# A change to a kernel

A Trainium2 kernel in Tile. Each change is traced through the code before it is run; then its result is given, and at the end why.

## The inputs

From the reference program:

~~~python
kernel_name = 'mk_cond_resid_d2_seqx_r2_135c8f'
~~~

The reference program's inputs, by name, type and shape:

~~~text
x: float32 [64, 128, 2048]
itok_B_0_15: int32 [64]
itok_B_78_3631: int32 [64]
L0_cond_weights: float32 [16, 128, 128]
L1_cond_log_dt: float32 [128]
L1_cond_C: float32 [128, 64, 2]
L1_cond_log_A_real: float32 [128, 64]
L1_cond_A_imag: float32 [128, 64]
L1_cond_D: float32 [128]
~~~

## The kernel

This version passes the check below. Lines that stand in the diff are not repeated here, as marked.

~~~python
import math
from contextlib import ExitStack
import numpy as np
import concourse.bass as bass
import concourse.tile as tile
from concourse import mybir
from concourse._compat import with_exitstack
from concourse.masks import make_identity
F32 = mybir.dt.float32
I32 = mybir.dt.int32
AF = mybir.ActivationFunctionType
ALU = mybir.AluOpType
PSUM = bass.MemoryType.PSUM
DRAM = bass.MemoryType.DRAM
P = 128
MAGIC = 12582912.0
MAGIC12 = 3072.0
TWO_PI = 6.283185
INV_2PI = 1.0 / (2.0 * math.pi)
INV_2PI_HI = round(INV_2PI * 2**14) / 2**14
INV_2PI_LO = INV_2PI - INV_2PI_HI
# ... lines 22 to 206 stand in the diff
    tc: tile.TileContext,
    x: bass.AP,
    cond: bass.AP,
    length: bass.AP,
    weights: bass.AP,
    log_dt: bass.AP,
    c_in: bass.AP,
    log_a_real: bass.AP,
    a_imag: bass.AP,
    d_in: bass.AP,
# ... lines 217 to 237 stand in the diff
    s0 = ctx.enter_context(tc.tile_pool(name="s0", bufs=6))
    dram = ctx.enter_context(tc.tile_pool(name="dram", bufs=1, space=DRAM))
    psp = ctx.enter_context(tc.tile_pool(name="psp", bufs=1, space=PSUM))
    scr = [dram.tile([P, C, HL], F32, tag=f"scr{s}", name=f"scr{s}") for s in range(NS)]
    kpad = dram.tile([C, KP], F32, tag="kpad", name="kpad")
    carry = dram.tile([NP, P, 2, B], F32, tag="carry", name="carry")
    w1d = dram.tile([S * C, C], F32, tag="w1d", name="w1d")
    rowid = const.tile([P, B], I32, tag="rowid", name="rowid")
    ident = const.tile([P, P], F32, tag="ident", name="ident")
    ptab = const.tile([P, NPAR, NP], F32, tag="ptab", name="ptab")
# ... lines 248 to 258 stand in the diff
        nc.sync.dma_start(xbs[s, n], src.rearrange("b c t -> c b t"))
    def weigh(s, b):
        w1s[s, b] = s0.tile([P, C], F32, tag="w1", name=f"w1_{s}_{b}")
# ... lines 262 to 410 stand in the diff
    NI = NS * NG
    def seg(i):
        return divmod(i, NG)
    def load(i):
        s, g = seg(i)
        xs[i] = big.tile([P, CG, HL], F32, tag="x", name=f"x_{i}")
        nc.sync.dma_start(xs[i], scr[s][:, g * CG : (g + 1) * CG, :])
    def weights_of(i):
        s, g = seg(i)
        tts[i] = s1.tile([P, CG, Q], F32, tag="tt", name=f"tt_{i}")
        row = kpad[g * CG : (g + 1) * CG, :]
        nc.gpsimd.dma_start(tts[i], bass.AP(row.tensor, row.offset, [[1, P], [KP, CG], [1, Q]]))
        pb = psp.tile([P, GP, 2, P], F32, tag="tr", name=f"pb_{i}", bufs=2)
        for d in range(GP):
            pair = g * GP + d
            for part in range(2):
# ... lines 427 to 439 stand in the diff
        first = ss[i][:, :, :, 0, 0, :]
        if s == 0:
            nc.gpsimd.memset(first, 0.0)
        else:
# ... lines 444 to 450 stand in the diff
            for c in range(2):
# ... lines 452 to 458 stand in the diff
        def times(row, new, src, own, d):
            pair = g * GP + d
            factor = ptab[:, row, pair : pair + 1]
            nc.vector.scalar_tensor_tensor(new[:, d, 0:2], src, factor, own[:, d, 0:2], ALU.mult, ALU.add)
        for m in range(max(lo, 1 if s == 0 else 0), min(hi, NQ if s < NS - 1 else NQ - 1)):
            f, k = divmod(m, KK)
            old, own = st[:, :, :, k, f, :], st[:, :, :, k + 1, f, :]
            new = st[:, :, :, 0, 1, :] if m == KK - 1 else own
            for d in range(GP):
                times(LR, new, old[:, d, 0:2], own, d)
                if d == 0:
                    nc.vector.tensor_scalar(old[:, :, 2], old[:, :, 0], -1.0, None, ALU.mult)
            for d in range(GP):
                times(LI, new, old[:, d, 1:3], new, d)
    def carry_on(i):
        s, g = seg(i)
# ... lines 475 to 488 stand in the diff
        pair = g * GP + d
        st = ss[i]
        e = es[pair // TP]
        for k in range(KK):
            for part in range(2):
                for c in range(2):
                    nc.tensor.matmul(
                        ys[i, d][:, c, k, :],
                        st[half[c], d, part, k, :, :].rearrange("p f b -> p (f b)"),
                        e[half[c], pair % TP, part, 0:Q],
                        start=False,
                        stop=(part == 1),
                        skip_group_check=True,
# ... lines 502 to 508 stand in the diff
    def store(i):
        s, g = seg(i)
        for f in range(2):
            t0 = s * SL + f * HL
            nc.sync.dma_start(out[:, g * CG : (g + 1) * CG, t0 : t0 + HL], xs[i][half[f]])
        del xs[i]
# ... lines 515 to 524 stand in the diff
            project(s, b, q, psp.tile([P, BK], F32, tag="tr", name=f"p0_{s}_{b}_{q}", bufs=2))
            done += 1
    def prepare(n):
        nonlocal begun, told
        while begun < min(n + BT * QB, len(pieces)):
            fetch(pieces[begun][0], pieces[begun][1] // BT)
            begun += BT * QB
        while told < min(n, len(pieces)):
            weigh(*pieces[told][:2])
# ... lines 534 to 555 stand in the diff
            scan(i + 1, 0, 2 if seg(i + 1)[0] == 0 else 1)
        for d in range(GP):
            if i >= 0:
                outputs(i, d)
            if nxt and d == 0:
                scan(i + 1, 2, 3) if seg(i + 1)[0] == 0 else scan(i + 1, 1, 2)
        if nxt:
# ... lines 563 to 575 stand in the diff
    "itok_B_78_3631",
    "L0_cond_weights",
    "L1_cond_log_dt",
    "L1_cond_C",
    "L1_cond_log_A_real",
    "L1_cond_A_imag",
    "L1_cond_D",
]
def kernel(**inputs):
    import concourse.bacc as bacc
    from concourse.bass_utils import run_bass_kernel_spmd
    nc = bacc.Bacc("TRN2", target_bir_lowering=False, num_devices=1)
    arrays, args = {}, []
    for name in _INS:
        a = np.ascontiguousarray(inputs[name])
        arrays[f"in_{name}_dram"] = a
        args.append(nc.dram_tensor(f"in_{name}_dram", a.shape, mybir.dt.from_np(a.dtype), kind="ExternalInput").ap())
    shape = arrays["in_x_dram"].shape
    args.append(nc.dram_tensor("out_0_dram", shape, F32, kind="ExternalOutput").ap())
    with tile.TileContext(nc) as tc:
        cond_resid_ssm_kernel(tc, *args)
    r = run_bass_kernel_spmd(nc, [arrays], core_ids=[0])
    return r.results[0]["out_0_dram"]
~~~

## The check

Each version is built for the chip and then run in the instruction-level simulator with its race detector on. The run must end, and the outputs must be finite and agree with the reference within bounds. A version can fail by a data race, a semaphore race, a deadlock, NaN or inf, wrong values, a read of memory that it has not written, or a refusal by the build. The simulator fills memory that was never written with NaN and refuses most reads of bytes that still belong to an earlier tile. Tile gives a tile its slot at its first write; tiles of one tag take their slots in the order in which the code first writes them, while other ready work may be reordered; a deadlock over slots is found when the kernel is built.

## Change 1, to the kernel above

~~~diff
--- before.py
+++ after.py
@@ -22,185 +22,268 @@
 LN2_HI = round(math.log(2.0) * 2**14) / 2**14
 LN2_LO = math.log(2.0) - LN2_HI
 LOG2E = 1.0 / math.log(2.0)
-DRE, FHI, FLO, CR, CI, LR, LI = range(7)
-NPAR = 7
+DRE, FHI, FLO, PHI, AMP, NAMP, LR, LI = range(8)
+NPAR = 8
 Q = 128
-NS = 2
-GP = 2
+SEGS = (1024, 1024)
 TP = 4
-def _frac(nc, t, k):
-    nc.vector.tensor_scalar(k, t, MAGIC, MAGIC, ALU.add, ALU.subtract)
-    nc.vector.tensor_tensor(t, t, k, ALU.subtract)
-def _exp(nc, pool, out, x, n, name):
-    k = pool.tile([P, n], F32, tag=f"{name}_k", name=f"{name}_k")
-    ki = pool.tile([P, n], I32, tag=f"{name}_ki", name=f"{name}_ki")
-    nc.vector.tensor_scalar(x, x, -87.0, 88.0, ALU.max, ALU.min)
-    nc.vector.tensor_scalar(k, x, LOG2E, MAGIC, ALU.mult, ALU.add)
-    nc.vector.tensor_scalar(k, k, MAGIC, None, ALU.subtract)
-    nc.vector.scalar_tensor_tensor(x, k, -LN2_HI, x, ALU.mult, ALU.add)
-    nc.vector.scalar_tensor_tensor(x, k, -LN2_LO, x, ALU.mult, ALU.add)
-    nc.vector.tensor_scalar(out, x, 1.0 / math.factorial(8), 1.0 / math.factorial(7), ALU.mult, ALU.add)
-    for d in range(6, -1, -1):
-        nc.vector.tensor_tensor(out, out, x, ALU.mult)
-        nc.vector.tensor_scalar(out, out, 1.0 / math.factorial(d), None, ALU.add)
-    nc.vector.tensor_scalar(ki, k, 127.0, float(2**23), ALU.add, ALU.mult)
-    nc.vector.tensor_tensor(out, out, ki.bitcast(F32), ALU.mult)
-def _parameters(nc, pool, psp, ptab, wk, ident, log_dt, c_in, log_a_real, a_imag, meanwhile):
-    N = a_imag.shape[1]
-    V = nc.vector
-    def new(name, n=N):
-        return pool.tile([P, n], F32, tag=name, name=name)
-    logs = new("logs", N + 1)
-    nc.scalar.dma_start(logs[:, 0:1], log_dt.rearrange("(h o) -> h o", o=1))
-    nc.scalar.dma_start(logs[:, 1 : N + 1], log_a_real)
-    aim = new("aim")
-    nc.scalar.dma_start(aim, a_imag)
-    cc = pool.tile([P, N, 2], F32, tag="cc", name="cc")
-    nc.scalar.dma_start(cc, c_in)
-    exps = new("exps", N + 1)
-    _exp(nc, pool, exps, logs, N + 1, "xl")
-    dt = exps[:, 0:1]
-    are = new("are")
-    V.tensor_scalar(are, exps[:, 1 : N + 1], -1.0, None, ALU.mult)
-    dre = new("dre")
-    V.tensor_scalar(dre, are, dt, None, ALU.mult)
-    dim = new("dim")
-    V.tensor_scalar(dim, aim, dt, None, ALU.mult)
-    hi, lo, fhi, flo = new("hi"), new("lo"), new("fhi"), new("flo")
-    V.tensor_scalar(lo, dim, 4097.0, None, ALU.mult)
-    V.tensor_tensor(hi, lo, dim, ALU.subtract)
-    V.tensor_tensor(hi, lo, hi, ALU.subtract)
-    V.tensor_tensor(lo, dim, hi, ALU.subtract)
-    V.tensor_scalar(fhi, dim, INV_2PI, MAGIC12, ALU.mult, ALU.add)
-    V.tensor_scalar(fhi, fhi, MAGIC12, None, ALU.subtract)
-    V.scalar_tensor_tensor(flo, hi, INV_2PI_HI, fhi, ALU.mult, ALU.subtract)
-    V.scalar_tensor_tensor(flo, lo, INV_2PI_HI, flo, ALU.mult, ALU.add)
-    V.scalar_tensor_tensor(flo, dim, INV_2PI_LO, flo, ALU.mult, ALU.add)
-    turns = pool.tile([P, 2, 2, N], F32, tag="turns", name="turns")
-    tk = pool.tile([P, 2, 2, N], F32, tag="tk", name="tk")
-    for i, steps in enumerate((1.0, float(Q))):
-        t, k = turns[:, i, 0, :], tk[:, i, 0, :]
-        V.tensor_scalar(t, fhi, steps, None, ALU.mult)
-        _frac(nc, t, k)
-        V.scalar_tensor_tensor(t, flo, steps, t, ALU.mult, ALU.add)
-        _frac(nc, t, k)
-        V.tensor_scalar(turns[:, i, 1, :], t, 0.25, None, ALU.add)
-        _frac(nc, turns[:, i, 1, :], tk[:, i, 1, :])
-    trig = pool.tile([P, 2, 2, N], F32, tag="trig", name="trig")
-    half = new("half")
-    meanwhile()
-    nc.scalar.activation(trig, turns, AF.Sin, scale=TWO_PI)
-    nc.scalar.activation(half, turns[:, 0, 0, :], AF.Sin, scale=TWO_PI / 2)
-    x, em = new("x"), new("em")
-    V.tensor_scalar(x, dre, -32.0, 1.0 / 64, ALU.max, ALU.mult)
-    V.tensor_scalar(em, x, 1.0 / math.factorial(9), 1.0 / math.factorial(8), ALU.mult, ALU.add)
+ATAN = [
+    c / (4 * math.pi)
+    for c in (
+        0.9999993329,
+        -0.3332985605,
+        0.1994653599,
+        -0.1390853351,
+        0.0964200441,
+        -0.0559098861,
+        0.0218612288,
+        -0.0040540580,
+    )
+]
+def _weave(*chains):
+    chains = list(chains)
+    while chains:
+        for chain in list(chains):
+            if chain in chains and next(chain, chain) is chain:
+                chains = [c for c in chains if c is not chain]
+            yield
+def _exp(V, out, x, k, ki):
+    V.tensor_scalar(x, x, -87.0, 88.0, ALU.max, ALU.min)
+    yield
+    V.tensor_scalar(k, x, LOG2E, MAGIC, ALU.mult, ALU.add)
+    yield
+    V.tensor_scalar(k, k, MAGIC, None, ALU.subtract)
+    yield
+    V.scalar_tensor_tensor(x, k, -LN2_HI, x, ALU.mult, ALU.add)
+    yield
+    V.scalar_tensor_tensor(x, k, -LN2_LO, x, ALU.mult, ALU.add)
+    yield
+    V.tensor_scalar(out, x, 1.0 / math.factorial(8), None, ALU.mult)
+    yield
+    V.tensor_scalar(ki, k, 127.0, float(2**23), ALU.add, ALU.mult)
     for d in range(7, 0, -1):
-        V.tensor_tensor(em, em, x, ALU.mult)
-        V.tensor_scalar(em, em, 1.0 / math.factorial(d), None, ALU.add)
-    V.tensor_tensor(em, em, x, ALU.mult)
-    for _ in range(6):
-        V.scalar_tensor_tensor(em, em, 2.0, em, ALU.add, ALU.mult)
-    zr, zi, tmp = new("zr"), new("zi"), new("tmp")
-    V.tensor_tensor(zr, em, trig[:, 0, 1, :], ALU.mult)
-    V.tensor_tensor(half, half, half, ALU.mult)
-    V.scalar_tensor_tensor(zr, half, -2.0, zr, ALU.mult, ALU.add)
-    V.scalar_tensor_tensor(zi, em, 1.0, trig[:, 0, 0, :], ALU.add, ALU.mult)
-    cr, ci = cc[:, :, 0], cc[:, :, 1]
-    nr, ni = new("nr"), new("ni")
-    V.tensor_tensor(nr, cr, zr, ALU.mult)
-    V.tensor_tensor(tmp, ci, zi, ALU.mult)
-    V.tensor_tensor(nr, nr, tmp, ALU.subtract)
-    V.tensor_tensor(ni, cr, zi, ALU.mult)
-    V.tensor_tensor(tmp, ci, zr, ALU.mult)
-    V.tensor_tensor(ni, ni, tmp, ALU.add)
-    big, ar, ai, den = new("big"), new("ar"), new("ai"), new("den")
-    V.tensor_scalar(big, aim, -1.0, None, ALU.mult)
-    V.tensor_tensor(big, big, aim, ALU.max)
-    V.scalar_tensor_tensor(big, are, -1.0, big, ALU.mult, ALU.max)
-    V.reciprocal(big, big)
-    V.tensor_tensor(ar, are, big, ALU.mult)
-    V.tensor_tensor(ai, aim, big, ALU.mult)
-    V.tensor_tensor(den, ar, ar, ALU.mult)
-    V.tensor_tensor(tmp, ai, ai, ALU.mult)
-    V.tensor_tensor(den, den, tmp, ALU.add)
-    V.reciprocal(den, den)
-    V.tensor_tensor(den, den, big, ALU.mult)
-    gr, gi = new("gr"), new("gi")
-    V.tensor_tensor(gr, nr, ar, ALU.mult)
-    V.tensor_tensor(tmp, ni, ai, ALU.mult)
-    V.tensor_tensor(gr, gr, tmp, ALU.add)
-    V.tensor_tensor(gr, gr, den, ALU.mult)
-    V.tensor_tensor(gi, ni, ar, ALU.mult)
-    V.tensor_tensor(tmp, nr, ai, ALU.mult)
-    V.tensor_tensor(gi, gi, tmp, ALU.subtract)
-    V.tensor_tensor(gi, gi, den, ALU.mult)
-    x2, s, r, i2, p, q = new("x2"), new("s"), new("r"), new("i2"), new("p"), new("q")
-    def root(y, x):
-        nc.scalar.activation(y, x, AF.Sqrt)
-        V.tensor_scalar(y, y, 1e-20, None, ALU.max)
-        V.reciprocal(tmp, y)
-        V.tensor_tensor(tmp, tmp, x, ALU.mult)
-        V.tensor_tensor(y, y, tmp, ALU.add)
-        V.tensor_scalar(y, y, 0.5, None, ALU.mult)
-    V.scalar_tensor_tensor(s, gr, -1.0, gr, ALU.mult, ALU.max)
-    V.scalar_tensor_tensor(p, gi, -1.0, gi, ALU.mult, ALU.max)
-    V.tensor_tensor(s, s, p, ALU.max)
-    V.tensor_scalar(s, s, 1e-30, None, ALU.max)
-    V.reciprocal(x2, s)
-    V.tensor_tensor(r, gr, x2, ALU.mult)
-    V.tensor_tensor(i2, gi, x2, ALU.mult)
-    V.tensor_scalar(s, s, 2.0, None, ALU.mult)
-    V.tensor_tensor(p, r, r, ALU.mult)
-    V.tensor_tensor(q, i2, i2, ALU.mult)
-    V.tensor_tensor(p, p, q, ALU.add)
-    root(q, p)
-    V.scalar_tensor_tensor(p, r, -1.0, r, ALU.mult, ALU.max)
-    V.tensor_tensor(x2, q, p, ALU.add)
-    V.tensor_scalar(x2, x2, 0.5, None, ALU.mult)
-    root(p, x2)
-    V.reciprocal(q, p)
-    V.scalar_tensor_tensor(q, q, 0.5, i2, ALU.mult, ALU.mult)
-    root(x2, s)
-    V.tensor_tensor(p, p, x2, ALU.mult)
-    V.tensor_tensor(q, q, x2, ALU.mult)
-    c1r, c1i = new("c1r"), new("c1i")
-    V.tensor_scalar(r, r, 0.0, None, ALU.is_lt)
-    V.tensor_tensor(tmp, q, p, ALU.subtract)
-    V.tensor_tensor(tmp, tmp, r, ALU.mult)
-    V.tensor_tensor(c1r, p, tmp, ALU.add)
-    V.tensor_tensor(c1i, q, tmp, ALU.subtract)
-    mag = pool.tile([P, N], F32, tag="mag2", name="mag2")
-    arg = pool.tile([P, N], F32, tag="arg2", name="arg2")
-    V.tensor_scalar(arg, dre, float(Q), None, ALU.mult)
-    _exp(nc, pool, mag, arg, N, "xm")
-    lr, li = new("lr"), new("li")
-    V.tensor_tensor(lr, mag, trig[:, 1, 1, :], ALU.mult)
-    V.tensor_tensor(li, mag, trig[:, 1, 0, :], ALU.mult)
-    rows = pool.tile([P, NPAR, 2, N], F32, tag="rows", name="rows")
-    for row, src, scale in (
-        (DRE, dre, 1.0),
-        (FHI, fhi, 1.0),
-        (FLO, flo, 1.0),
-        (CR, c1r, 1.0),
-        (CI, c1i, 1.0),
-        (LR, lr, 1.0),
-        (LI, li, 1.0),
-    ):
+        V.scalar_tensor_tensor(out, out, 1.0 / math.factorial(d), x, ALU.add, ALU.mult)
+        yield
+    V.scalar_tensor_tensor(out, out, 1.0, ki.bitcast(F32), ALU.add, ALU.mult)
+    yield
+class _Parameters:
+    def __init__(self, nc, pool, psp, ptab, wk, ident, log_dt, c_in, log_a_real, a_imag):
+        self.nc, self.V, self.psp, self.ptab, self.wk, self.ident = nc, nc.vector, psp, ptab, wk, ident
+        N = self.N = a_imag.shape[1]
+        self.pool = pool
+        self.logs = self.new("logs", N + 1)
+        nc.scalar.dma_start(self.logs[:, 0:1], log_dt.rearrange("(h o) -> h o", o=1))
+        nc.scalar.dma_start(self.logs[:, 1 : N + 1], log_a_real)
+        self.aim = self.new("aim")
+        nc.scalar.dma_start(self.aim, a_imag)
+        self.cc = pool.tile([P, N, 2], F32, tag="cc", name="cc")
+        nc.scalar.dma_start(self.cc, c_in)
+        self.exps = self.new("exps", N + 1)
+        self.dre, self.dim = self.new("dre"), self.new("dim")
+        self.fhi, self.flo = self.new("fhi"), self.new("flo")
+        self.turns = pool.tile([P, 2, 2, N], F32, tag="turns", name="turns")
+        self.trig = pool.tile([P, 2, 2, N], F32, tag="trig", name="trig")
+        self.half = self.new("half")
+        self.em, self.mag, self.den = self.new("em"), self.new("mag"), self.new("den")
+        self.ar, self.ai = self.new("ar"), self.new("ai")
+        self.gr, self.gi = self.new("gr"), self.new("gi")
+        self.phi = pool.tile([P, 2, N], F32, tag="phi", name="phi")
+        self.turn1 = pool.tile([P, 2, N], F32, tag="turn1", name="turn1")
+    def new(self, name, n=None, dtype=F32):
+        return self.pool.tile([P, n or self.N], dtype, tag=name, name=name)
+    def rates(self):
+        N, V = self.N, self.V
+        yield from _exp(V, self.exps, self.logs, self.new("xl_k", N + 1), self.new("xl_ki", N + 1, I32))
+        dt = self.exps[:, 0:1]
+        V.tensor_scalar(self.dim, self.aim, dt, None, ALU.mult)
+        yield
+        V.tensor_scalar(self.dre, self.exps[:, 1 : N + 1], dt, -1.0, ALU.mult, ALU.mult)
+        yield
+    def frequencies(self):
+        V, dim, fhi, flo, turns = self.V, self.dim, self.fhi, self.flo, self.turns
+        hi, lo = self.new("hi"), self.new("lo")
+        tk = self.pool.tile([P, 2, self.N], F32, tag="tk", name="tk")
+        V.tensor_scalar(lo, dim, 4097.0, None, ALU.mult)
+        yield
+        V.tensor_scalar(fhi, dim, INV_2PI, MAGIC12, ALU.mult, ALU.add)
+        V.tensor_tensor(hi, lo, dim, ALU.subtract)
+        yield
+        V.tensor_scalar(fhi, fhi, MAGIC12, None, ALU.subtract)
+        V.tensor_tensor(hi, lo, hi, ALU.subtract)
+        yield
+        V.tensor_scalar(turns[:, 0, 0, :], fhi, 1.0, None, ALU.mult)
+        V.tensor_scalar(turns[:, 0, 1, :], fhi, float(Q), None, ALU.mult)
+        V.tensor_tensor(lo, dim, hi, ALU.subtract)
+        yield
+        V.scalar_tensor_tensor(flo, hi, INV_2PI_HI, fhi, ALU.mult, ALU.subtract)
+        V.tensor_scalar(tk, turns[:, 0], MAGIC, MAGIC, ALU.add, ALU.subtract)
+        yield
+        V.scalar_tensor_tensor(flo, lo, INV_2PI_HI, flo, ALU.mult, ALU.add)
+        V.tensor_tensor(turns[:, 0], turns[:, 0], tk, ALU.subtract)
+        yield
+        V.scalar_tensor_tensor(flo, dim, INV_2PI_LO, flo, ALU.mult, ALU.add)
+        yield
+        for i, steps in enumerate((1.0, float(Q))):
+            V.scalar_tensor_tensor(turns[:, 0, i, :], flo, steps, turns[:, 0, i, :], ALU.mult, ALU.add)
+        yield
+        V.tensor_scalar(tk, turns[:, 0], MAGIC, MAGIC, ALU.add, ALU.subtract)
+        yield
+        V.tensor_tensor(turns[:, 0], turns[:, 0], tk, ALU.subtract)
+        yield
+        V.tensor_scalar(turns[:, 1], turns[:, 0], 0.25, None, ALU.add)
+        yield
+        V.tensor_scalar(tk, turns[:, 1], MAGIC, MAGIC, ALU.add, ALU.subtract)
+        yield
+        V.tensor_tensor(turns[:, 1], turns[:, 1], tk, ALU.subtract)
+        yield
+    def sines(self):
+        self.nc.scalar.activation(self.trig, self.turns, AF.Sin, scale=TWO_PI)
+        self.nc.scalar.activation(self.half, self.turns[:, 0, 0, :], AF.Sin, scale=TWO_PI / 2)
+    def decays(self):
+        V, x, em = self.V, self.new("x"), self.em
+        V.tensor_scalar(x, self.dre, -32.0, 1.0 / 64, ALU.max, ALU.mult)
+        yield
+        V.tensor_scalar(em, x, 1.0 / math.factorial(9), None, ALU.mult)
+        yield
+        for d in range(8, 0, -1):
+            V.scalar_tensor_tensor(em, em, 1.0 / math.factorial(d), x, ALU.add, ALU.mult)
+            yield
+        for _ in range(6):
+            V.scalar_tensor_tensor(em, em, 2.0, em, ALU.add, ALU.mult)
+            yield
+    def inverse(self):
+        V, are, aim = self.V, self.exps[:, 1 : self.N + 1], self.aim
+        big, tmp, ar, ai, den = self.new("big"), self.new("tmp0"), self.ar, self.ai, self.den
+        V.scalar_tensor_tensor(big, aim, -1.0, aim, ALU.mult, ALU.max)
+        yield
+        V.tensor_tensor(big, big, are, ALU.max)
+        yield
+        V.reciprocal(big, big)
+        yield
+        V.scalar_tensor_tensor(ar, are, -1.0, big, ALU.mult, ALU.mult)
+        V.tensor_tensor(ai, aim, big, ALU.mult)
+        yield
+        V.tensor_tensor(den, ar, ar, ALU.mult)
+        V.tensor_tensor(tmp, ai, ai, ALU.mult)
+        yield
+        V.tensor_tensor(den, den, tmp, ALU.add)
+        yield
+        V.reciprocal(den, den)
+        yield
+        V.tensor_tensor(den, den, big, ALU.mult)
+        yield
+    def decay_of_chunk(self):
+        arg = self.new("arg")
+        self.V.tensor_scalar(arg, self.dre, float(Q), None, ALU.mult)
+        yield
+        yield from _exp(self.V, self.mag, arg, self.new("xm_k"), self.new("xm_ki", None, I32))
+    def gains(self):
+        V, trig, half, em = self.V, self.trig, self.half, self.em
+        zr, zi, nr, ni = self.new("zr"), self.new("zi"), self.new("nr"), self.new("ni")
+        t1, t2, gr, gi = self.new("t1"), self.new("t2"), self.gr, self.gi
+        V.tensor_tensor(half, half, half, ALU.mult)
+        V.tensor_tensor(zr, em, trig[:, 1, 0, :], ALU.mult)
+        V.scalar_tensor_tensor(zi, em, 1.0, trig[:, 0, 0, :], ALU.add, ALU.mult)
+        V.scalar_tensor_tensor(zr, half, -2.0, zr, ALU.mult, ALU.add)
+        cr, ci = self.cc[:, :, 0], self.cc[:, :, 1]
+        V.tensor_tensor(t1, ci, zi, ALU.mult)
+        V.tensor_tensor(ni, cr, zi, ALU.mult)
+        V.tensor_tensor(nr, cr, zr, ALU.mult)
+        V.tensor_tensor(t2, ci, zr, ALU.mult)
+        V.tensor_tensor(nr, nr, t1, ALU.subtract)
+        V.tensor_tensor(ni, ni, t2, ALU.add)
+        V.tensor_tensor(gr, nr, self.ar, ALU.mult)
+        V.tensor_tensor(t2, nr, self.ai, ALU.mult)
+        V.tensor_tensor(t1, ni, self.ai, ALU.mult)
+        V.tensor_tensor(gi, ni, self.ar, ALU.mult)
+        V.tensor_tensor(gr, gr, t1, ALU.add)
+        V.tensor_tensor(gi, gi, t2, ALU.subtract)
+        V.tensor_tensor(gr, gr, self.den, ALU.mult)
+        V.tensor_tensor(gi, gi, self.den, ALU.mult)
+        yield
+    def phases(self):
+        V, gr, gi, phi = self.V, self.gr, self.gi, self.phi[:, 0, :]
+        a, b, z, zz = self.new("a"), self.new("b"), self.new("z"), self.new("zz")
+        sw, neg = self.new("sw"), self.new("neg")
+        V.scalar_tensor_tensor(a, gr, -1.0, gr, ALU.mult, ALU.max)
+        V.scalar_tensor_tensor(b, gi, -1.0, gi, ALU.mult, ALU.max)
+        yield
+        V.tensor_tensor(z, a, b, ALU.max)
+        V.tensor_tensor(sw, b, a, ALU.is_gt)
+        yield
+        V.tensor_scalar(z, z, 1e-30, None, ALU.max)
+        V.tensor_tensor(a, a, b, ALU.min)
+        yield
+        V.reciprocal(z, z)
+        yield
+        V.tensor_tensor(z, z, a, ALU.mult)
+        yield
+        V.tensor_tensor(zz, z, z, ALU.mult)
+        V.tensor_scalar(neg, gr, 0.0, None, ALU.is_lt)
+        yield
+        V.tensor_scalar(phi, zz, ATAN[7], None, ALU.mult)
+        yield
+        for d in range(6, 0, -1):
+            V.scalar_tensor_tensor(phi, phi, ATAN[d], zz, ALU.add, ALU.mult)
+            yield
+        V.scalar_tensor_tensor(phi, phi, ATAN[0], z, ALU.add, ALU.mult)
+        yield
+        for mirror, at in ((sw, 0.125), (neg, 0.25)):
+            V.tensor_scalar(a, phi, -2.0, at, ALU.mult, ALU.add)
+            yield
+            V.tensor_tensor(a, a, mirror, ALU.mult)
+            yield
+            V.tensor_tensor(phi, phi, a, ALU.add)
+            yield
+        V.tensor_scalar(a, gi, 0.0, -2.0, ALU.is_lt, ALU.mult)
+        yield
+        V.scalar_tensor_tensor(phi, a, 1.0, phi, ALU.add, ALU.mult)
+        yield
+        V.tensor_scalar(self.phi[:, 1, :], phi, 0.25, None, ALU.add)
+        yield
+    def phase_sines(self):
+        self.nc.scalar.activation(self.turn1, self.phi, AF.Sin, scale=TWO_PI)
+    def sizes(self):
+        V, gr, gi = self.V, self.gr, self.gi
+        sin, cos = self.turn1[:, 0, :], self.turn1[:, 1, :]
+        self.wr, self.wi = self.new("wr"), self.new("wi")
+        p, q, self.amp = self.new("p"), self.new("q"), self.new("amp")
+        V.tensor_tensor(p, sin, sin, ALU.mult)
+        V.tensor_tensor(q, sin, cos, ALU.mult)
+        yield
+        V.tensor_scalar(p, p, -4.0, 2.0, ALU.mult, ALU.add)
+        V.scalar_tensor_tensor(q, q, 4.0, gi, ALU.mult, ALU.mult)
+        yield
+        V.tensor_tensor(p, p, gr, ALU.mult)
+        yield
+        V.tensor_tensor(self.amp, p, q, ALU.add)
+        yield
+        V.tensor_tensor(self.wr, self.amp, cos, ALU.mult)
+        V.scalar_tensor_tensor(self.wi, self.amp, -1.0, sin, ALU.mult, ALU.mult)
+        yield
+    def steps_of_chunk(self):
+        self.lr, self.li = self.new("lr"), self.new("li")
+        self.V.tensor_tensor(self.lr, self.mag, self.trig[:, 1, 1, :], ALU.mult)
+        self.V.tensor_tensor(self.li, self.mag, self.trig[:, 0, 1, :], ALU.mult)
+        yield
+    def spread(self, name, *rows):
+        N, V = self.N, self.V
+        out = self.pool.tile([P, 4, 2, N], F32, tag=name, name=name)
+        for i, (src, scale) in enumerate(rows):
+            V.tensor_scalar(out[:, i], src.unsqueeze(1).to_broadcast([P, 2, N]), scale, None, ALU.mult)
+        return out
+    def lay(self, name, rows, n, to):
+        ps = self.psp.tile([P, 4, P], F32, tag="tr", name=name, bufs=2)
+        for k in range(n):
+            self.nc.tensor.transpose(ps[:, k, :], rows[:, k].rearrange("p a n -> p (a n)"), self.ident)
         for f in range(2):
-            V.tensor_scalar(rows[:, row, f, :], src, scale, None, ALU.mult)
-    for r0 in range(0, NPAR, 4):
-        n = min(4, NPAR - r0)
-        ps = psp.tile([P, 4, P], F32, tag="tr", name=f"ppar_{r0}", bufs=2)
-        for k in range(n):
-            nc.tensor.transpose(ps[:, k, :], rows[:, r0 + k, :, :].rearrange("p a n -> p (a n)"), ident)
-        for f in range(2):
-            lanes = slice(f * N, (f + 1) * N)
-            V.tensor_copy(ptab[lanes, r0 : r0 + n, :], ps[lanes, 0:n, f::2])
-    V.memset(wk, 0.0)
-    for f in range(2):
-        lanes = slice(f * N, (f + 1) * N)
-        V.tensor_copy(wk[lanes, 0, :, f], ptab[lanes, CR, :])
-        V.tensor_scalar(wk[lanes, 1, :, f], ptab[lanes, CI, :], -1.0, None, ALU.mult)
+            lanes = slice(f * self.N, (f + 1) * self.N)
+            got = ps[lanes, 0:n, :].rearrange("p k (j f d) -> p f k j d", f=2, d=2)[:, f]
+            self.V.tensor_copy(to(lanes, f, n), got)
+    def row(self, r0):
+        return lambda lanes, f, n: self.ptab[lanes, r0 : r0 + n, :].rearrange("p k (j d) -> p k j d", d=2)
+    def weight(self, lanes, f, n):
+        return self.wk[lanes, 0:n, :, f].rearrange("p k (j d) -> p k j d", d=2)
 @with_exitstack
 def cond_resid_ssm_kernel(
     ctx: ExitStack,
@@ -217,21 +300,25 @@
     out: bass.AP,
 ):
     nc = tc.nc
+    ctx.enter_context(tc.manual_schedule())
     B, C, L = x.shape
     S = weights.shape[0]
     N = a_imag.shape[1]
-    SL = L // NS
+    NS = len(SEGS)
+    SL = SEGS[0]
     HL = SL // 2
     KK = HL // Q
     NQ = 2 * KK
     BK = 512
     NP = C // 2
+    GP = 8 // KK
     NG = NP // GP
     CG = 2 * GP
     NT = NP // TP
     NE = Q + 1
     KP = 2 * Q
-    assert C == P == Q and B == P // 2 and N == P // 2 and KK * P == BK and TP * Q == BK
+    assert sum(SEGS) == L and set(SEGS) == {SL} and KK == 4
+    assert C == P == Q and B == P // 2 and N == P // 2 and TP * Q == BK
     const = ctx.enter_context(tc.tile_pool(name="const", bufs=1))
     tab = ctx.enter_context(tc.tile_pool(name="tab", bufs=1))
     big = ctx.enter_context(tc.tile_pool(name="big", bufs=9))
@@ -248,11 +335,15 @@
     wk = const.tile([P, 2, NP, 2], F32, tag="wk", name="wk")
     drow = const.tile([2, NP], F32, tag="drow", name="drow")
     quarter = const.tile([P, 1], F32, tag="quarter", name="quarter")
-    nc.vector.memset(quarter, math.pi / 2)
     steps = const.tile([P, NE], F32, tag="steps", name="steps")
     mask = const.tile([P, NS, HL], I32, tag="mask", name="mask")
     xbs, w1s = {}, {}
     BT = 2
+    QB = SL // BK
+    RAW = 8
+    AHEAD = 8
+    WAHEAD = 4
+    w_rows = weights.rearrange("s c d -> (s c) d")
     def fetch(s, n):
         xbs[s, n] = big.tile([P, BT, SL], F32, tag="x", name=f"xb_{s}_{n}")
         src = x[n * BT : (n + 1) * BT, :, s * SL : (s + 1) * SL]
@@ -262,149 +353,185 @@
         nc.gpsimd.indirect_dma_start(
             out=w1s[s, b],
             out_offset=None,
-            in_=w1d,
+            in_=w_rows if s == 0 and b < RAW else w1d,
             in_offset=bass.IndirectOffsetOnAxis(ap=rowid[:, b : b + 1], axis=0),
         )
+    def add_one(b):
+        nc.vector.tensor_tensor(w1s[0, b], w1s[0, b], ident, ALU.add)
     def project(s, b, q, ps):
         n, r = divmod(b, BT)
         own = xbs[s, n][:, r, :]
         cols = slice(q * BK, (q + 1) * BK)
         nc.tensor.matmul(ps, w1s[s, b], own[:, cols], start=True, stop=True)
         nc.scalar.copy(own[:, cols], ps)
-        if q == SL // BK - 1:
+        if q == QB - 1:
             to = scr[s].rearrange("(f b) c t -> b c f t", f=2)[b]
             nc.scalar.dma_start(to, own.rearrange("c (f t) -> c f t", f=2))
             del w1s[s, b]
             if r == BT - 1:
                 del xbs[s, n]
-    AHEAD = 8
-    WARM = 6
-    WAHEAD = 4
     def batch0(b):
         if b % BT == 0 and b // BT + AHEAD < B // BT:
             fetch(0, b // BT + AHEAD)
         if b + WAHEAD < B:
             weigh(0, b + WAHEAD)
         ps = psp.tile([P, 2, BK], F32, tag="y", name=f"p0_0_{b}", bufs=2)
-        for q in range(SL // BK):
+        for q in range(QB):
             project(0, b, q, ps[:, q])
+    V = nc.vector
     with tc.tile_pool(name="setup", bufs=1) as setup:
         ci = setup.tile([P, B], I32, tag="ci", name="ci")
         nc.sync.dma_start(ci, cond.rearrange("(o b) -> o b", o=1).to_broadcast([P, B]))
-        wall = setup.tile([P, S, C], F32, tag="wall", name="wall")
-        nc.sync.dma_start(wall, weights.rearrange("s c d -> c s d"))
-        for n in range(AHEAD):
-            fetch(0, n)
-        make_identity(nc, ident)
+        par = _Parameters(nc, setup, psp, ptab, wk, ident, log_dt, c_in, log_a_real, a_imag)
         chi = setup.tile([P, 1], I32, tag="chi", name="chi")
         chf = setup.tile([P, 1], F32, tag="chf", name="chf")
         nc.gpsimd.iota(chi, [[0, 1]], base=0, channel_multiplier=1)
-        nc.vector.tensor_copy(chf, chi)
+        make_identity(nc, ident)
+        wall = setup.tile([P, S, C], F32, tag="wall", name="wall")
+        for n in range(AHEAD):
+            fetch(0, n)
+            if n == 2:
+                nc.sync.dma_start(wall, weights.rearrange("s c d -> c s d"))
         cf = setup.tile([P, B], F32, tag="cf", name="cf")
         ck = setup.tile([P, B], F32, tag="ck", name="ck")
-        nc.vector.tensor_copy(cf, ci)
-        nc.vector.tensor_scalar(ck, cf, 0.0, float(S), ALU.is_lt, ALU.mult)
-        nc.vector.tensor_tensor(cf, cf, ck, ALU.add)
-        nc.vector.tensor_scalar(cf, cf, 0.0, float(S - 1), ALU.max, ALU.min)
-        nc.vector.tensor_scalar(cf, cf, float(C), chf, ALU.mult, ALU.add)
-        nc.vector.tensor_copy(rowid, cf)
-        nc.vector.tensor_tensor(wall, wall, ident.unsqueeze(1).to_broadcast([P, S, C]), ALU.add)
-        nc.gpsimd.dma_start(w1d.rearrange("(s c) d -> c s d", s=S), wall)
+        V.tensor_copy(chf, chi)
+        V.memset(quarter, math.pi / 2)
+        V.memset(wk, 0.0)
+        zero = setup.tile([P, Q], F32, tag="zero", name="zero")
+        V.memset(zero, 0.0)
+        V.tensor_copy(cf, ci)
+        V.tensor_scalar(ck, cf, 0.0, float(S), ALU.is_lt, ALU.mult)
+        V.tensor_tensor(cf, cf, ck, ALU.add)
+        V.tensor_scalar(cf, cf, 0.0, float(S - 1), ALU.max, ALU.min)
+        V.tensor_scalar(cf, cf, float(C), chf, ALU.mult, ALU.add)
+        V.tensor_copy(rowid, cf)
+        for b in range(WAHEAD):
+            weigh(0, b)
+        li = setup.tile([P, 1], I32, tag="li", name="li")
+        with nc.allow_non_contiguous_dma(reason="128 gains and 64 lengths"):
+            nc.scalar.dma_start(
+                drow.rearrange("c (j d) -> c j d", d=2), d_in.rearrange("(j c d) -> c j d", c=2, d=2)
+            )
+            for f in range(2):
+                nc.scalar.dma_start(li[f * B : (f + 1) * B, :], length.rearrange("(b o) -> b o", o=1))
+        nc.scalar.dma_start(kpad[:, Q:KP], zero)
         stepi = setup.tile([P, NE], I32, tag="stepi", name="stepi")
         ti = setup.tile([P, HL], I32, tag="ti", name="ti")
         nc.gpsimd.iota(stepi, [[-1, NE]], base=Q, channel_multiplier=0)
         nc.gpsimd.iota(ti, [[1, HL]], base=0, channel_multiplier=0)
-        for b in range(WAHEAD):
-            weigh(0, b)
-        li = setup.tile([P, 1], I32, tag="li", name="li")
-        with nc.allow_non_contiguous_dma(reason="128 gains and 64 lengths"):
-            nc.scalar.dma_start(drow, d_in.rearrange("(p c) -> c p", c=2))
-            for f in range(2):
-                nc.scalar.dma_start(li[f * B : (f + 1) * B, :], length.rearrange("(b o) -> b o", o=1))
-        zero = setup.tile([P, Q], F32, tag="zero", name="zero")
-        nc.vector.memset(zero, 0.0)
-        nc.scalar.dma_start(kpad[:, Q:KP], zero)
-        def meanwhile():
-            for b in range(WARM):
-                batch0(b)
-        _parameters(nc, setup, psp, ptab, wk, ident, log_dt, c_in, log_a_real, a_imag, meanwhile)
-        nc.vector.tensor_scalar(drow, drow, 1.0, None, ALU.add)
-        nc.vector.tensor_copy(steps, stepi)
+        def run(chain, n=None):
+            for _ in chain if n is None else zip(range(n), chain):
+                pass
         lf = setup.tile([P, 1], F32, tag="lf", name="lf")
         tf = setup.tile([P, HL], F32, tag="tf", name="tf")
-        nc.vector.tensor_copy(lf, li)
-        nc.vector.tensor_copy(tf, ti)
-        nc.vector.tensor_scalar(tf[B:P], tf[B:P], float(HL), None, ALU.add)
-        for s in range(NS):
-            if s:
-                nc.vector.tensor_scalar(tf, tf, float(SL), None, ALU.add)
-            nc.vector.tensor_scalar(mask[:, s, :], tf, lf, None, ALU.is_lt)
+        def masks():
+            V.tensor_scalar(drow, drow, 1.0, None, ALU.add)
+            V.tensor_copy(lf, li)
+            V.tensor_copy(steps, stepi)
+            yield
+            V.tensor_copy(tf, ti)
+            yield
+            V.tensor_scalar(tf[B:P], tf[B:P], float(HL), None, ALU.add)
+            yield
+            for s in range(NS):
+                if s:
+                    V.tensor_scalar(tf, tf, float(SL), None, ALU.add)
+                    yield
+                V.tensor_scalar(mask[:, s, :], tf, lf, None, ALU.is_lt)
+                yield
+        making = par.rates()
+        for b in range(3):
+            run(making, 5)
+            add_one(b)
+        run(making)
+        freq = par.frequencies()
+        others = _weave(par.decays(), par.decay_of_chunk(), par.inverse())
+        run(_weave(freq, others), 10)
+        add_one(3)
+        batch0(0)
+        batch0(1)
+        run(_weave(freq, others), 12)
+        add_one(4)
+        run(freq)
+        t1 = par.spread("rows1", (par.dre, 1.0), (par.fhi, 1.0), (par.flo, 1.0))
+        add_one(5)
+        batch0(2)
+        batch0(3)
+        par.sines()
+        run(others, 12)
+        par.lay("ppar_1", t1, 3, par.row(DRE))
+        add_one(6)
+        V.tensor_tensor(wall, wall, ident.unsqueeze(1).to_broadcast([P, S, C]), ALU.add)
+        nc.gpsimd.dma_start(w1d.rearrange("(s c) d -> c s d", s=S), wall)
+        add_one(7)
+        batch0(4)
+        run(others)
+        run(par.gains())
+        batch0(5)
+        run(_weave(par.phases(), masks(), par.steps_of_chunk()))
+        batch0(6)
+        batch0(7)
+        par.phase_sines()
+        t2 = par.spread("rows2", (par.phi[:, 0, :], 1.0))
+        batch0(8)
+        par.lay("ppar_2", t2, 1, par.row(PHI))
+        run(par.sizes())
+        t3 = par.spread("rows3", (par.amp, 1.0), (par.amp, -1.0), (par.lr, 1.0), (par.li, 1.0))
+        batch0(9)
+        par.lay("ppar_3", t3, 4, par.row(AMP))
+        t4 = par.spread("rows4", (par.wr, 1.0), (par.wi, 1.0))
+        par.lay("ppar_4", t4, 2, par.weight)
     es = [tab.tile([P, TP, 2, NE], F32, tag=f"e{g}", name=f"e_{g}") for g in range(NT)]
-    def sizes(g):
+    ts, ks = {}, {}
+    def par_of(row, g, i):
+        return ptab[:, row, g * TP + i : g * TP + i + 1]
+    def exps(g):
         for i in range(TP):
-            p = g * TP + i
-            nc.scalar.activation(es[g][:, i, 0, :], steps, AF.Exp, scale=ptab[:, DRE, p : p + 1])
-    def table(g):
-        e = es[g]
-        t = tab.tile([P, 2, TP, NE], F32, tag="t", name=f"t_{g}")
-        k = tab.tile([P, TP, NE], F32, tag="k", name=f"k_{g}")
-        def par(row, i):
-            return ptab[:, row, g * TP + i : g * TP + i + 1]
+            nc.scalar.activation(es[g][:, i, 0, :], steps, AF.Exp, scale=par_of(DRE, g, i))
+    def angles(g):
+        t = ts[g] = tab.tile([P, 2, TP, NE], F32, tag="t", name=f"t_{g}")
+        a, r = t[:, 0], t[:, 1]
         for i in range(TP):
-            nc.vector.tensor_scalar(t[:, 0, i, :], steps, par(FHI, i), None, ALU.mult)
-        yield
-        _frac(nc, t[:, 0], k)
-        yield
+            V.tensor_scalar(a[:, i, :], steps, par_of(FHI, g, i), None, ALU.mult)
+        V.tensor_scalar(r, a, MAGIC, MAGIC, ALU.add, ALU.subtract)
+        V.tensor_tensor(a, a, r, ALU.subtract)
         for i in range(TP):
-            nc.vector.scalar_tensor_tensor(t[:, 0, i, :], steps, par(FLO, i), t[:, 0, i, :], ALU.mult, ALU.add)
-        yield
-        _frac(nc, t[:, 0], k)
-        yield
-        nc.vector.scalar_tensor_tensor(t[:, 1], t[:, 0], -1.0, t[:, 0], ALU.mult, ALU.max)
-        yield
-        nc.scalar.activation(t[:, 0], t[:, 0], AF.Sin, scale=TWO_PI)
-        nc.scalar.activation(t[:, 1], t[:, 1], AF.Sin, bias=quarter, scale=-TWO_PI)
-        yield
-        for f in range(2):
-            nc.vector.tensor_tensor(t[:, f], t[:, f], e[:, :, 0, :], ALU.mult)
-            yield
-        stt = nc.vector.scalar_tensor_tensor
-        for i in range(TP):
-            sin, cos = t[:, 0, i, :], t[:, 1, i, :]
-            nc.vector.tensor_scalar(k[:, i, :], sin, par(CI, i), None, ALU.mult)
-            nc.vector.tensor_scalar(sin, sin, par(CR, i), None, ALU.mult)
-            stt(e[:, i, 0, :], cos, par(CR, i), k[:, i, :], ALU.mult, ALU.subtract)
-            stt(e[:, i, 1, :], cos, par(CI, i), sin, ALU.mult, ALU.add)
-            yield
-        pk = psp.tile([2, TP, Q], F32, tag="tr", name=f"pk_{g}", bufs=2)
+            V.tensor_scalar(r[:, i, :], steps, par_of(FLO, g, i), par_of(PHI, g, i), ALU.mult, ALU.add)
+        V.tensor_tensor(a, a, r, ALU.add)
+        V.tensor_scalar(r, a, MAGIC, MAGIC, ALU.add, ALU.subtract)
+        V.tensor_tensor(a, a, r, ALU.subtract)
+        V.scalar_tensor_tensor(r, a, -1.0, a, ALU.mult, ALU.max)
+    def sines(g):
+        nc.scalar.activation(ts[g][:, 0], ts[g][:, 0], AF.Sin, scale=TWO_PI)
+        nc.scalar.activation(ts[g][:, 1], ts[g][:, 1], AF.Sin, bias=quarter, scale=-TWO_PI)
+    def tables(g):
+        V.tensor_tensor(es[g][:, :, 1, :], ts[g][:, 0], es[g][:, :, 0, :], ALU.mult)
+        V.tensor_tensor(es[g][:, :, 0, :], ts[g][:, 1], es[g][:, :, 0, :], ALU.mult)
+        del ts[g]
+    def lags(g):
+        pk = ks[g] = psp.tile([2, TP, Q], F32, tag="tr", name=f"pk_{g}", bufs=2)
         for i in range(TP):
             for part in range(2):
-                nc.tensor.matmul(
-                    pk[:, i, :], wk[:, part, g * TP + i, :], e[:, i, part, 1:NE], start=(part == 0), stop=(part == 1)
-                )
+                w = wk[:, part, g * TP + i, :]
+                nc.tensor.matmul(pk[:, i, :], w, es[g][:, i, part, 1:NE], start=(part == 0), stop=(part == 1))
+    def keep_lags(g):
         krow = tab.tile([2, TP, Q], F32, tag="krow", name=f"krow_{g}")
-        nc.scalar.copy(krow, pk)
-        yield
+        nc.scalar.copy(krow, ks[g])
+        ks[g] = krow
+    def store_lags(g):
+        krow = ks.pop(g)
         last = krow[:, :, Q - 1]
-        nc.vector.tensor_tensor(last, last, drow[:, g * TP : (g + 1) * TP], ALU.add)
+        V.tensor_tensor(last, last, drow[:, g * TP : (g + 1) * TP], ALU.add)
         h0 = 2 * g * TP
-        nc.gpsimd.dma_start(kpad[h0 : h0 + 2 * TP, 0:Q].rearrange("(p c) q -> c p q", c=2), krow)
-        yield
-    def tables():
-        for g in range(NT):
-            yield from table(g)
-    making = tables()
-    def advance(n):
-        for _ in range(n):
-            next(making, None)
-    advance(5)
-    for b in range(WARM, B):
-        batch0(b)
-        if b - WARM < NT // 2:
-            sizes(2 * (b - WARM))
-            sizes(2 * (b - WARM) + 1)
-        else:
-            advance(4)
+        to = kpad[h0 : h0 + 2 * TP, 0:Q].rearrange("(j c d) q -> c j d q", c=2, d=2)
+        nc.gpsimd.dma_start(to, krow.rearrange("c (j d) q -> c j d q", d=2))
+    plan = {}
+    for g in range(NT):
+        a = 13 + 5 * g // 2
+        for lag, step in enumerate((angles, sines, tables, lags, keep_lags, store_lags)):
+            plan.setdefault(a + lag, []).insert(0, (step, g))
+        early = 10 + g if g < 4 else 12 + 10 * (g // 4) + g % 4 // 2
+        plan.setdefault(early, []).append((exps, g))
     s1 = ctx.enter_context(tc.tile_pool(name="s1", bufs=2))
     xs, us, ss, bts, tts, ys = {}, {}, {}, {}, {}, {}
     half = [slice(0, B), slice(B, P)]
@@ -427,13 +554,16 @@
                 nc.tensor.transpose(pb[:, d, part, :], es[pair // TP][:, pair % TP, part, 1:NE], ident)
         bts[i] = s1.tile([P, GP, 2, P], F32, tag="bt", name=f"bt_{i}")
         nc.scalar.copy(bts[i], pb)
-    def turn(i, c):
-        u = s1.tile([P, KK, P], F32, tag="u", name=f"u_{i}_{c}", bufs=CG + 2)
-        tr = psp.tile([P, KK, P], F32, tag="tr", name=f"tr_{i}_{c}", bufs=2)
+    def channel(n):
+        return n % 2 * 2 + n // 2
+    def turn(i, n):
+        c = channel(n)
+        u = s1.tile([P, KK, P], F32, tag="u", name=f"u_{i}_{n}", bufs=CG + 2)
+        tr = psp.tile([P, KK, P], F32, tag="tr", name=f"tr_{i}_{n}", bufs=2)
         for k in range(KK):
             nc.tensor.transpose(tr[:, k, :], xs[i][:, c, k * Q : (k + 1) * Q], ident)
         nc.scalar.copy(u, tr)
-        us[i, c] = u
+        us[i, n] = u
     def states(i):
         s, g = seg(i)
         ss[i] = s1.tile([P, GP, 3, KK + 1, 2, B], F32, tag="s", name=f"s_{i}", bufs=2)
@@ -444,7 +574,8 @@
             for d in range(GP):
                 nc.gpsimd.dma_start(first[:, d, 0:2], carry[g * GP + d])
     def inputs(i, d):
-        last = seg(i)[0] == NS - 1
+        s, g = seg(i)
+        last = s == NS - 1
         nv = BK - B if last else BK
         for part in range(2):
             v = psp.tile([P, BK], F32, tag="v", name=f"v_{i}_{d}_{part}", bufs=2)
@@ -452,7 +583,8 @@
                 rhs = us[i, 2 * d + c].rearrange("p k r -> p (k r)")
                 nc.tensor.matmul(v[half[c], 0:nv], bts[i][:, d, part, half[c]], rhs[:, 0:nv], start=True, stop=True)
             own = ss[i][:, d, part, 1:, :, :].rearrange("p k f b -> p (k f b)")
-            nc.scalar.activation(own[:, 0:nv], v[:, 0:nv], AF.Copy, scale=(1.0 if part == 0 else -1.0))
+            row = ptab[:, (AMP, NAMP)[part], g * GP + d : g * GP + d + 1]
+            nc.scalar.activation(own[:, 0:nv], v[:, 0:nv], AF.Copy, scale=row)
     def scan(i, lo, hi):
         s, g = seg(i)
         st = ss[i]
@@ -475,14 +607,14 @@
         if s < NS - 1:
             for d in range(GP):
                 nc.gpsimd.dma_start(carry[g * GP + d], ss[i][:, d, 0:2, KK, 1, :])
-    def inside(i, c):
-        if c % 2 == 0:
-            ys[i, c // 2] = psp.tile([P, 2, KK, Q], F32, tag="y", name=f"y_{i}_{c}", bufs=2)
-        y = ys[i, c // 2][:, c % 2]
-        u = us.pop((i, c))
+    def inside(i, n):
+        if n % 2 == 0:
+            ys[i, n // 2] = psp.tile([P, 2, KK, Q], F32, tag="y", name=f"y_{i}_{n}", bufs=2)
+        y = ys[i, n // 2][:, n % 2]
+        u = us.pop((i, n))
         for k in range(KK):
             nc.tensor.matmul(
-                y[:, k, :], u[:, k, :], tts[i][:, c, :], start=(k == 0), stop=False, skip_group_check=True
+                y[:, k, :], u[:, k, :], tts[i][:, channel(n), :], start=(k == 0), stop=False, skip_group_check=True
             )
     def outputs(i, d):
         s, g = seg(i)
@@ -502,7 +634,7 @@
                     )
         keep_k = mask[:, s, :].rearrange("r (k t) -> r k t", k=KK)
         nc.vector.copy_predicated(
-            xs[i][:, 2 * d : 2 * d + 2, :].rearrange("r c (k t) -> r c k t", k=KK),
+            xs[i][:, d::2, :].rearrange("r c (k t) -> r c k t", k=KK),
             keep_k.unsqueeze(1).to_broadcast([P, 2, KK, Q]),
             ys.pop((i, d))[:, :, :, ::-1],
         )
@@ -515,10 +647,10 @@
     SPAN = 28
     QB = SL // BK
     pieces = [(s, b, q) for s in range(1, NS) for b in range(B) for q in range(QB)]
+    FILL = 12
     begun = told = done = 0
     def due(i):
-        s, k = divmod(max(i, 0), NG)
-        return min(len(pieces), s * B * QB + min(B * QB, B * QB * k // SPAN))
+        return min(len(pieces), FILL + (len(pieces) - FILL) * (i + 1) // SPAN)
     def some(n):
         nonlocal begun, told, done
         for s, b, q in pieces[done : done + n]:
@@ -534,22 +666,21 @@
             told += QB
     def iteration(i):
         nxt = i + 1 < NI
-        if i + 2 < NI and i >= 0:
-            load(i + 2)
+        if i + 3 < NI:
+            load(i + 3)
         if nxt:
             weights_of(i + 1)
             states(i + 1)
         prepare(due(i + 1))
         quota = due(i) - done
-        for c in range(CG):
+        for n in range(CG):
             if nxt:
-                turn(i + 1, c)
+                turn(i + 1, n)
             if i >= 0:
-                inside(i, c)
-            some(quota * (c + 1) // CG - quota * c // CG)
+                inside(i, n)
+            some(quota * (n + 1) // CG - quota * n // CG)
         if i >= 0:
             carry_on(i)
-        advance(4)
         if nxt:
             for d in range(GP):
                 inputs(i + 1, d)
@@ -563,13 +694,18 @@
             scan(i + 1, 3 if seg(i + 1)[0] == 0 else 2, NQ)
         if i >= 0:
             store(i)
+    for b in range(10, B):
+        batch0(b)
+        for step, g in plan.get(b, ()):
+            step(g)
+        if b >= 60:
+            prepare(b - 59)
+    prepare(8)
     load(0)
     load(1)
-    iteration(-1)
-    with tc.manual_schedule():
-        for i in range(NI):
-            iteration(i)
-    assert next(making, None) is None
+    some(8)
+    for i in range(-1, NI):
+        iteration(i)
 _INS = [
     "x",
     "itok_B_0_15",
~~~

### Trace

1. Hunks in order.
- Head: parameter rows become DRE, FHI, FLO, PHI, AMP, NAMP, LR, LI (NPAR 8). `SEGS=(1024,1024)` replaces NS. `_parameters` becomes the class `_Parameters`, made of generators, with `lay` using PSUM tag "tr".
- Kernel entry: `ctx.enter_context(tc.manual_schedule())` now covers the whole kernel. Pools const and tab (bufs=1) and big (bufs=9) stand as context.
- Fetch and weigh: RAW=8, `w_rows` is gathered for the first batches, and `add_one` adds the identity to tag "w1".
- Setup body: a hand-written interleave of parameter chains and `batch0(0..9)`.
- Tables: one generator is split into `angles`, `sines`, `tables`, `lags`, `keep_lags`, `store_lags`, placed by `plan` together with `exps`. They use tags "t", "e{g}", "tr", "krow".
- Iteration: `channel(n)` pairing, AMP/NAMP as activation scale, `xs[i][:, d::2]`, `load(i + 3)`, a new `due`.
- Tail: `for b in range(10, B)` runs `batch0(b)` and then the plan entries for b. The old inner `with tc.manual_schedule()` goes.

2. Numbers: HL=512, KK=4, NQ=8, GP=2, NG=32, CG=4, NP=64, NT=16, QB=2, NI=64, 128 pieces.

3. Does the x tag (9 slots) overrun? Setup fetches tiles 0..7, and batch 0 fetches tile 8, making nine. Batch 2 fetches tile 9 after batches 0 and 1, the users of tile 0, have been written. Batch 46 fetches 31, the last. At b=60 `prepare(1)` fetches two segment-1 tiles while at most tile 30 (for b=61) and tile 31 are live. `prepare(8)` fetches a third, and two loads follow. Nine slots cover that.

4. Is `add_one(b)` always after `weigh(0,b)` and before its projection? `for b in range(WAHEAD): weigh(0, b)` covers 0..3. `batch0(0)` weighs 4, `batch0(1)` 5, `batch0(2)` 6, `batch0(3)` 7. `add_one(4)` follows `batch0(1)`, `add_one(5)` follows that, and 6 and 7 follow `batch0(3)`. Each stands before its own batch. `batch0(4)` weighs row 8 from `w1d`, and the line `nc.gpsimd.dma_start(w1d...` stands before it. At most five w1 tiles live in six slots.

5. PSUM space: "tr" 2 × one bank, "y" 2 × two banks, "v" 2 × one bank, total eight. The `lay` tile [P,4,P] is 2 KiB, one bank, and `pk` [2,4,128] is too.

6. ptab rows: `row(DRE)` lays 3 rows at 0..2, `row(PHI)` one at 3, `row(AMP)` four at 4..7 in the order amp, -amp, lr, li. This matches `range(8)`. The new `scale=row` in `inputs` is a [P,1] SBUF operand, which the Trainium skill allows as a pointer operand for ScalarE's scale.

7. Sine arguments: the ATAN coefficients carry 1/(4π), so phi stays within ±0.25 turn, and phi + 0.25 reaches at most 0.5. No argument passes π.

8. The plan by hand: `a = 13 + 5 * g // 2` gives g=0:13, 1:15, 2:18, 3:20, 4:23, ..., 15:50. The last `store_lags` is at 55, below 64, so every step runs. exps run at 10..13 for g<4 and at 22, 22, 23, 23 for 4..7, each before the matching `tables` (g=4: 25; g=7: 32).

9. Order inside one b: each step is put in with `plan.setdefault(a + lag, []).insert(0, (step, g))`. For g=0: angles 13, sines 14, tables 15, lags 16, keep 17, store 18. For g=1: angles at 15. The g=0 pass leaves plan[15]=[(tables,0)]. The g=1 pass then inserts at index 0, so plan[15] starts [(angles,1),(tables,0)]. Thus angles(1) is issued before tables(0).

10. Does the t tag hold both? `t = ts[g] = tab.tile([P, 2, TP, NE], F32, tag="t", name=f"t_{g}")` has no bufs argument, and the pool line reads `tile_pool(name="tab", bufs=1)`. One slot exists. t_0 is first written by angles(0) at b=13, rewritten by sines(0) at 14, and last read by `V.tensor_tensor(es[g][:, :, 1, :], ts[g][:, 0], ...)` and its neighbour in tables(0) at 15.

11. At b=15 the first instruction of angles(1), `V.tensor_scalar(a[:, i, :], ...)`, is the first write of t_1 and needs t_0's slot. t_0 frees only after tables(0), which stands behind angles(1) on the same vector queue. Could the scheduler let tables(0) go first? An automatic schedule might, as it may move other ready work. The new line `ctx.enter_context(tc.manual_schedule())` is entered at the kernel's top, and the batches no longer run outside it, so the written order stands. With the written order kept on VectorE, tables(0) cannot pass a waiting angles(1). The cycle is closed.

12. Would a different gap have avoided it? g=1 to 2 has gap 3 (15 to 18): tables(1) at 17 precedes angles(2) at 18. The gap-2 pairs 0-1, 2-3, 4-5 and so on all meet it, the first at b=15.

13. Remaining places: krow (one slot) is written at a+4 and last read at a+5, while the next keep is at a+6 or later, so it closes. pk holds one "tr" slot from a+3 to a+4, and nothing else takes "tr" in the b loop until `some(8)`. In the pairing, `channel` gives 0,2,1,3 and `d::2` takes channels d and d+2, consistent with n=2d, 2d+1.

14. Weighing: the only fault found is the one-slot tag "t" being re-claimed ahead of its last reader in the same engine's fixed order. It depends on no timing and would be met while slots are assigned during the build, before any data is computed. The remaining doubt is whether manual scheduling could still move tables(0) ahead. The forecast is a deadlock.

Verdict before the run: it deadlocks (chance of passing: 6 in 100).

### Result

The version deadlocked.

~~~text
DeadlockException: Deadlock detected!
Tile t_1_631 (needed by I-632, InstTensorScalarPtr from kernel.py::495) is waiting for a slot of tag 't' of pool 'tab' (bufs=1); all of that tag's slots are held by t_0_588.
Tile xb_0_17_685 (needed by I-686, InstDMACopy from kernel.py::350) is waiting for a slot of tag 'x' of pool 'big' (bufs=9); all of that tag's slots are held by xb_0_10_321, xb_0_11_428, xb_0_12_453, xb_0_13_532, xb_0_14_562, xb_0_15_607, xb_0_16_648, xb_0_8_228, xb_0_9_272.
If the tiles on a line above must be live at the same time, raise bufs= for their tag or give some of them another tag.
  line 731, in kernel: with tile.TileContext(nc) as tc:
~~~

## Trying a fix

Step 11 found this: t_1 is the tile of angles(1), t_0 the one tables(0) still reads, at b=15. The x line is a consequence: xb_0_17 needs xb_0_8, whose batch 17 copies stand behind sines(1) on ScalarE. Appending steps puts tables(g) before angles(g + 1).

~~~diff
--- before.py
+++ after.py
@@ -530,5 +530,5 @@
         a = 13 + 5 * g // 2
         for lag, step in enumerate((angles, sines, tables, lags, keep_lags, store_lags)):
-            plan.setdefault(a + lag, []).insert(0, (step, g))
+            plan.setdefault(a + lag, []).append((step, g))
         early = 10 + g if g < 4 else 12 + 10 * (g // 4) + g % 4 // 2
         plan.setdefault(early, []).append((exps, g))
~~~

Groups start two or three batches apart, so every tables(g) now precedes angles(g + 1), and one t slot suffices without more SBUF. Each krow is stored before the next keep_lags, and every exps(g) still stands in an earlier batch than its tables(g). By count the x tag peaks at nine in the iterations. The rewritten parameter numerics and the unprinted lines remain the main risk. Chance of passing: 85 in 100.

The patched version was refused by the build.

~~~text
ValueError: Unable to balance aps with more than 3 dims for APs kpad_76 and krow_0_681 with shapes [2, 2, 2, 128] and [2, 4, 1, 128]; aps [[512, 2], [1024, 2], [256, 2], [1, 128]] and [[512, 2], [128, 4], [1, 1], [1, 128]]
  Generated at kernel.py:527
  line 731, in kernel: with tile.TileContext(nc) as tc:
~~~

### A second try, on top of the first

The first fault is gone at b=15: the refusal names krow_0, whose store_lags(0) stands at b=18, behind the old stall, which hid it. Both access patterns are for one DMA of group 0. The kpad side, from `"(j c d) q -> c j d q"`, steps 512, 1024, 256 and 1 over counts 2, 2, 2, 128; c lies between j and d, and nothing merges. The krow side is [512, 2], [128, 4], [1, 1], [1, 128]. The balancer takes at most three dims, and the kpad side needs four. Change 1 brought this in with its new channel pairing, where the old `"(p c) q -> c p q"` had three. The pairing must stay. One DMA per j leaves c, d and q on both sides: steps 512, 256, 1 against 512, 128, 1. The d_in load has the same split, but no q, hence three dims.

~~~diff
--- before.py
+++ after.py
@@ -524,6 +524,7 @@
         V.tensor_tensor(last, last, drow[:, g * TP : (g + 1) * TP], ALU.add)
         h0 = 2 * g * TP
-        to = kpad[h0 : h0 + 2 * TP, 0:Q].rearrange("(j c d) q -> c j d q", c=2, d=2)
-        nc.gpsimd.dma_start(to, krow.rearrange("c (j d) q -> c j d q", d=2))
+        for j in range(TP // 2):
+            to = kpad[h0 + 4 * j : h0 + 4 * j + 4, 0:Q].rearrange("(c d) q -> c d q", c=2)
+            nc.gpsimd.dma_start(to, krow[:, 2 * j : 2 * j + 2, :])
     plan = {}
     for g in range(NT):
~~~

Each of the two DMAs per group has three dims, with counts 2, 2, 128 on both sides. Together they write the eight rows of the group once, row 4j + 2c + d from krow[c, 2j + d], as before. Both read krow before the next keep_lags takes its only slot, which Tile orders. They add 16 DMAs. No run has reached the simulator yet, so a further hidden fault or wrong values remain possible. Chance of passing: 82 in 100.

The patched version passed the check.

The patched version passes, so both deadlock lines and the refusal are gone; it was not run on a chip. The patch cures both faults and keeps the pairing, but gives up the single `kpad` store per group for two. The edit to `.append((step, g))` was also run alone: the deadlock report was gone, but the build refused the `kpad` store. The split store was run only together with it. The first forecast's "By count the x tag peaks at nine in the iterations" is off: four `load` tiles and at most four fetched ones make eight there. The nine are reached in the batches.

## Why change 1 failed

Where the written order is kept on an engine, the last reader of a tile must not stand behind the first write of the tile that needs its slot, nor wait for work that stands behind that write. The rule rests on the printed pool line and the deadlock; before the change, `yield from table(g)` finished one group first.

The second rule comes from the refusal: after merging, a DMA side may have at most three dims. The old `"(p c) q -> c p q"` kept to it.

On a chip. The build stops while the instructions are being ordered, so no program exists and nothing reaches a chip.

The trace in hindsight. The forecast was right, and by the reported cause; steps 9 to 11 decided it and hold. Step 11 rested on what `manual_schedule` does, whose code is not printed; the result settles step 14's doubt, since `tables(0)` was not moved ahead. Step 3 counts tag "x" for normal progress, and the pass bears it out. Step 13's pairing is consistent, and the patched version, which keeps it, gives values within bounds. The trace missed the second fault: step 13 checked which channels pair up, not the dims that the pairing gives the `kpad` store, so step 14 weighed only one of the two faults.

To carry over. Where a change lays staged steps out by hand under a fixed order, list the steps that share a tag, with the tag's `bufs` in hand, and check that no last reader of an old tile stands behind, or waits for work behind, the first write that needs its slot. Where a change rewrites the access pattern of a DMA, count the dims left on each side.
